# A change to a kernel

A Trainium2 kernel in raw Bass. Each change is traced through the code before it is run; then its result is given, and at the end why.

## The inputs

From the reference program:

~~~python
kernel_name = 'mk_adaln_ffn_d2_seqx_r8_a4fa26'
~~~

The reference program's inputs, by name, type and shape:

~~~text
x: float32 [4, 256, 128]
cond_1024: float32 [4, 128]
L0_cond_w_q: float32 [128, 128]
L0_cond_b_q: float32 [128]
L0_cond_w_k: float32 [128, 128]
L0_cond_b_k: float32 [128]
L0_cond_w_v: float32 [128, 128]
L0_cond_b_v: float32 [128]
L0_cond_w_o: float32 [128, 128]
L0_cond_b_o: float32 [128]
L0_cond_w_f1: float32 [128, 512]
L0_cond_b_f1: float32 [512]
L0_cond_w_f2: float32 [512, 128]
L0_cond_b_f2: float32 [128]
L0_cond_w_ada: float32 [128, 768]
L0_cond_b_ada: float32 [768]
L0_ffn_gate_w: float32 [64, 128]
L0_ffn_gate_bias: float32 [64]
L0_ffn_We_gate: float32 [64, 128, 64]
L0_ffn_We_up: float32 [64, 128, 64]
L0_ffn_We_down: float32 [64, 64, 128]
L0_ffn_Ws_gate: float32 [128, 64]
L0_ffn_Ws_up: float32 [128, 64]
L0_ffn_Ws_down: float32 [64, 128]
L1_cond_base_up: float32 [128, 128]
L1_cond_base_down: float32 [128, 128]
L1_cond_ln_gamma: float32 [128]
L1_cond_ln_beta: float32 [128]
L1_cond_W1: float32 [128, 128]
L1_cond_bias1: float32 [128]
L1_cond_W2: float32 [128, 4096]
L1_cond_bias2: float32 [4096]
L1_ffn_w_gate: float32 [384, 128]
L1_ffn_w_up: float32 [384, 128]
L1_ffn_w_down: float32 [128, 384]
~~~

## The kernel

This version passes the check below. Parts that the changes do not touch are left out, as marked.

~~~python
import math
from contextlib import ExitStack
import numpy as np
import concourse.bass as bass
from concourse import mybir
F32 = mybir.dt.float32
F32R = mybir.dt.float32r
I32 = mybir.dt.int32
ALU = mybir.AluOpType
ACT = mybir.ActivationFunctionType
X = mybir.AxisListType.X
EPS = 1e-7
MAX_TANH = float(np.float32(1.0 - 1e-5))
A_MAX = math.atanh(MAX_TANH)
# ... lines 15 to 17 left out
RSQRT_GUESS = float(0x5F3759DF)
INV_SQRT_LEAD = 0.2740593615314377
# ... lines 20 to 25 left out
def program(nc, a, out, cw_dram):
    x_d = a["x"].rearrange("b s d -> (b s) d")
    B, S, D = a["x"].shape
    TOK = B * S
    P = 128
    NT = TOK // P
# ... lines 32 to 34 left out
    FF = a["L0_cond_w_f1"].shape[1]
    KF = FF // P
    NE = a["L0_ffn_gate_w"].shape[0]
    NG = 8
    EG = NE // NG
# ... lines 40 to 44 left out
    BLK = 32
    HALF = 512
    PAIRS = NE // 2
    RING = 4
    WS = 4
    LAG = 3
# ... lines 51 to 56 stand in the diff
            return ctx.enter_context(nc.sbuf_tensor(name, shape, dt))
        sems = {}
        def sem(name):
            if name not in sems:
                sems[name] = ctx.enter_context(nc.semaphore(name))
            return sems[name]
        PS = ctx.enter_context(nc.psum_tensor("PS", [P, 8, HALF], F32))
        ident = sb("ident", [P, P])
        ones = sb("ones", [P, P])
        magic = sb("magic", [P, 1])
        magic_neg = sb("magic_neg", [P, 1])
# ... lines 68 to 79 left out
        w_f1 = sb("w_f1", [P, FF])
        FW = sb("FW", [P, KF, 2 * D + 1])
        GF = sb("GF", [P, 3 * D + 2])
        b_f2 = sb("b_f2", [P, D])
        gate_w = sb("gate_w", [NE, D])
        gate_wT = sb("gate_wT", [P, NE])
        gate_b = sb("gate_b", [P, NE])
# ... lines 87 to 104 left out
        uT = sb("uT", [P, TOK])
        xT = sb("xT", [P, TOK])
        SQ = sb("SQ", [P, 3 * NT * D])
# ... lines 108 to 110 left out
        pexp = sb("pexp", [P, 4, 2 * HALF])
# ... lines 112 to 114 left out
        st = sb("st", [P, 64, NT])
# ... lines 116 to 118 left out
        nh = sb("nh", [P, 4, 3 * NT * NH + 3 * NT])
        ar, wv, x1, tmp = (pexp[:, i, :].rearrange("p (t d) -> p t d", t=NT) for i in range(4))
        w2 = BIG2[:, :]
        qs = BIG1[:, 0, :].rearrange("p (t h c d) -> p t h c d", t=NT, h=NH, c=4)
        ks = BIG1[:, 1, :].rearrange("p (t h c d) -> p t h c d", t=NT, h=NH, c=4)
# ... lines 124 to 132 stand in the diff
        tb = SQ[:, 2 * HALF:4 * HALF].rearrange("p (s n) -> p s n", s=2)
        hb = SQ[:, 4 * HALF:6 * HALF].rearrange("p (s n) -> p s n", s=2)
        hsplit = qkT[:, :, :, :, :].rearrange("p a b g n -> p (a b g n)")\
            .rearrange("p (s c n) -> p s c n", s=4, c=2)
        hTs = sb("hTs", [P, 2, TOK], F32R)
# ... lines 138 to 145 stand in the diff
        c_cond = sb("c_cond", [B, D])
        csq = sb("csq", [B, D])
        cst = sb("cst", [B, 16])
        cT = sb("cT", [P, B])
        hcT = sb("hcT", [P, B])
        nhf = nh[:, :, :].rearrange("p a n -> p (a n)")
        low = nhf[:, 0:HALF].rearrange("p (k b r) -> p k b r", k=4, b=B)
        lowT = nhf[:, HALF:2 * HALF].rearrange("p (k n) -> p k n", k=4)
        oaf = o_acc[:, :, :, :].rearrange("p t h c -> p (t h c)")
        down_e = oaf[:, 0:HALF].rearrange("p (b n) -> p b n", b=B)
        up_e = oaf[:, HALF:2 * HALF].rearrange("p (b n) -> p b n", b=B)
# ... lines 157 to 161 left out
        gateI, upI, g2I, sgI = (v.bitcast(I32) for v in (gateF, upF, g2F, sgF))
        midT = ar[:, :, :].rearrange("p t d -> p (t d)")
# ... lines 164 to 166 left out
        res = ar
        table_scratch = sb("table_scratch", [P, 1])
# ... lines 169 to 183 left out
        HT = 4
        W = HT * NH
        def qk_parts(n, k):
            tiles = slice(HT * n, HT * n + HT)
# ... lines 188 to 191 left out
        def head_values(n, k):
            hr = 3 * (W + HT)
            f = nh[:, 1, n * hr + k * W:n * hr + (k + 1) * W].unsqueeze(2).to_broadcast([P, W, HD])
            return qkv[:, k, HT * n:HT * n + HT, :].rearrange("p t (h d) -> p (t h) d", d=HD), f
        def v_rows(n):
            return vs[:, HT * n:HT * n + HT, :, 0:HD].rearrange("p t h d -> p (t h) d")
# ... lines 198 to 208 left out
        def pair_mix(sp, j, e0):
            for k in range(2):
                sp.dma_start(ringc[64 * k:64 * k + 64, j, :],
                             cw_dram[bass.ds(e0 + k, 1), :].to_broadcast([64, TOK]))\
                    .then_inc(sem(f"mix_loaded{j}"), 16)
        @block.sync
        def _(sp):
# ... lines 216 to 253 left out
            sp.wait_ge(sem("cwT_ready"), 4)
            sp.dma_start(cw_dram[0:2 * RING, :], cwT[0:2 * RING, :]).then_inc(sem("cw_first"), 16)
            sp.dma_start(cw_dram[2 * RING:NE, :], cwT[2 * RING:NE, :]).then_inc(sem("cw_stored"), 16)
# ... lines 257 to 260 left out
            with sp.Fori(0, PAIRS // RING - 1) as it:
                for j in range(RING):
                    sp.wait_ge(sem("w_split"), RING * it + j + 1)
                    pair_weights(sp, j, 2 * (RING * (it + 1) + j))
                    sp.wait_ge(sem("h_done"), 2 * (RING * it + j + 1))
# ... lines 266 to 272 left out
        def _(pool):
            G = nc.gpsimd
            G.memset(ident[:, :], 0.0).then_inc(sem("pool_a"), 1)
            G.memset(ones[:, :], 1.0).then_inc(sem("ones_ready"), 1)
            G.memset(magic[:, :], ROUND).then_inc(sem("ones_ready"), 1)
            G.memset(magic_neg[:, :], -ROUND).then_inc(sem("ones_ready"), 1)
# ... lines 279 to 311 left out
            pool.wait_ge(sem("ar_ready"), NT)
            G.memset(low, 0.0).then_inc(sem("low_zero"), 1)
            def split_low(p, j):
                pool.wait_ge(sem("w_high"), p + 1)
                G.tensor_tensor(wsplit[:, j, :, 1, :], ringw[:, j, :, :], wsplit[:, j, :, 0, :].bitcast(F32),
                                ALU.subtract).then_inc(sem("w_split"), 1)
# ... lines 318 to 331 left out
        def _(pe):
# ... lines 333 to 341 left out
            T.transpose(PS[:, 5, 0:B], cond[:, :], ident[0:B, 0:B]).then_inc(sem("condT_mm"), 1)
# ... lines 343 to 354 left out
            T.transpose(PS[:, 5, P:P + NE], gate_w[:, :], ident[0:NE, 0:NE]).then_inc(sem("bup_mm"), 1)
# ... lines 356 to 380 left out
            def qk_transposes(n):
                t, src = n // 2, (qs, ks)[n % 2]
                pe.wait_ge(sem(("qks_ready", "qks_second")[t // HT]), n % 2 + 1)
# ... lines 384 to 428 left out
            T.transpose(PS[:, 1, 0:B], c_cond[:, :], ident[0:B, 0:B]).then_inc(sem("cT_mm"), 1)
# ... lines 430 to 462 left out
            def wo(n):
                pe.wait_ge(sem("ohT_ready"), n + 1)
                for t in range(HT * n, HT * n + HT):
                    m = T.matmul(PS[:, 2 + n, (t % 4) * P:(t % 4 + 1) * P], uT[:, t * P:(t + 1) * P], w_o[:, :],
# ... lines 467 to 471 left out
            for k in range(KF):
                m = T.transpose(PS[:, 4, k * P:(k + 1) * P], w_f1[:, k * P:(k + 1) * P], ident[:, :])
# ... lines 474 to 476 left out
            for i in range(9):
                m = T.transpose(PS[:, 5 + i // 4, (i % 4) * P:(i % 4 + 1) * P], q_w[:, i, :], ident[:, :])
            m.then_inc(sem("wqT_mm"), 1)
            def keep_clock(bank, count):
                for _ in range(count):
                    T.matmul(PS[:, bank, :], ident[:, :], w_f1[:, :], start=True, stop=True)
            keep_clock(3, 2)
# ... lines 484 to 494 left out
            pe.wait_ge(sem("ar_ready"), NT)
# ... lines 496 to 507 left out
            for n in range(2):
                pe.wait_ge(sem(("uT_ready", "uT_second")[n]), 4)
                T.matmul(PS[:, 2 + n, :], gram, uT[:, n * HALF:(n + 1) * HALF], start=True, stop=True)\
                    .then_inc(sem("y_mm"), 1)
            row_norms(1)
            for t in range(NT):
                if t % 4 == 0:
                    pe.wait_ge(sem("z_ready"), t // 4 + 1)
                m = T.matmul(PS[:, 7, t:t + 1], SQ[:, TOK + t * P:TOK + (t + 1) * P], ones[:, 0:1],
# ... lines 517 to 525 stand in the diff
            m.then_inc(sem("lowT_mm"), 1)
            pe.wait_ge(sem("lowT_ready"), 1)
            pe.wait_ge(sem("ar_ready"), NT + 1)
            for b in range(B):
                r0 = 32 * b
                T.matmul(PS[:, 4 + b, 0:P], lowT[r0:r0 + R, 2, :], lowT[r0:r0 + R, 3, :], start=True, stop=True)
# ... lines 532 to 537 stand in the diff
                if t % 4 == 0:
                    pe.wait_ge(sem("hT_ready"), t // 4 + 1)
                m = T.matmul(PS[:, 4, t * NE:(t + 1) * NE], hT[:, t * P:(t + 1) * P], gate_wT[:, :],
                             start=True, stop=True)
            m.then_inc(sem("route_mm"), 1)
            pe.wait_ge(sem("ld_sh"), 48)
            for par in range(2):
                tok = slice(par * HALF, (par + 1) * HALF)
                T.matmul(PS[0:64, par, :], ws_gate[:, :], hT[:, tok], start=True, stop=True).then_inc(sem("gate_mm"), 1)
                T.matmul(PS[0:64, 2 + par, :], ws_up[:, :], hT[:, tok], start=True, stop=True)\
# ... lines 548 to 554 left out
            def gate_up(q, par, j, first=False):
                x = hTs[:, :, par * HALF:(par + 1) * HALF]
                pe.wait_ge(sem("silu_done"), q - 1)
                three_pass(PS[:, par, :], wsplit[:, j, 0, :, :], x, P, True, True).then_inc(sem("gate_mm"), 1)
                pe.wait_ge(sem("t_done"), q - 1)
                three_pass(PS[:, 2 + par, :], wsplit[:, j, 1, :, :], x, P, True, True).then_inc(sem("up_mm"), 1)
            def down(q, slot, par, j, stop=False):
                pe.wait_ge(sem("lo_done"), q - 1)
                three_pass(PS[:, 4 + par, :], wsplit[:, j, 2, :, :], hsplit[:, slot, :, :], P, False, stop, True)\
                    .then_inc(sem("down_mm"), 1)
            UNITS = 2 * PAIRS
            STEP = 8
            pe.wait_ge(sem("hTs_low"), 2)
            pe.wait_ge(sem("w_split"), 1)
            for r in range(2):
                gate_up(r + 2, r, 0)
            for par in range(2):
# ... lines 572 to 581 stand in the diff
                    if turn > 0:
                        pe.wait_ge(sem("cwT_ready"), 2 * turn - 1 + n)
                    for t in range(HT):
                        c = slice(t * P, (t + 1) * P)
                        if experts is None:
                            m = T.transpose(PS[0:NE, 6 + n, c], tmp[:, HT * n + t, 0:NE], ident[:, :])
                        else:
                            for i, e in enumerate(experts):
                                m = T.matmul(PS[64 * i:64 * i + 64, 6 + n, c],
# ... lines 591 to 607 stand in the diff
                        pe.wait_ge(sem("w_split"), STEP // 2 * it + (k + LAG) // 2 + 1)
                    gate_up(STEP * it + k + LAG + 2, (k + LAG) % 2, (k + LAG) // 2 % WS)
                    down(STEP * it + k + 2, k % 4, k % 2, k // 2 % WS)
            for k in range(STEP):
                r = UNITS - STEP + k
                if k + LAG < STEP:
                    if (k + LAG) % 2 == 0:
                        pe.wait_ge(sem("w_split"), (r + LAG) // 2 + 1)
                    gate_up(r + LAG + 2, (k + LAG) % 2, (k + LAG) // 2 % WS)
                down(r + 2, k % 4, k % 2, k // 2 % WS, stop=(k >= STEP - 2))
# ... lines 618 to 632 left out
            for t in range(NT):
                m = T.transpose(PS[:, 4 + t // 4, (t % 4) * P:(t % 4 + 1) * P], x1T[:, t * P:(t + 1) * P], ident[:, :])
                if t % 4 == 3:
                    m.then_inc(sem("x1tok_mm"), 1)
            def spread_max(i):
                pe.wait_ge(sem("pmax_ready"), i + 1)
                T.transpose(PS[:, 7, (i % 4) * P:(i % 4 + 1) * P], gmx[:, i:i + 1].to_broadcast([P, P]), ident[:, :])\
                    .then_inc(sem("max_mm"), 1)
            def keep_clock(count):
                for _ in range(count):
                    T.matmul(PS[:, 6, :], ident[:, :], x1T[:, 0:HALF], start=True, stop=True)
            keep_clock(2)
            spread_max(0)
            keep_clock(2)
            for n in range(2 * MI):
# ... lines 648 to 651 left out
                T.matmul(PS[:, n, :], q_wT[:, 3 + n // 2, :], cq[:, n % 2 * HALF:(n % 2 + 1) * HALF],
                         start=True, stop=True).then_inc(sem("g_mm"), 1)
            for n in range(2 * MI):
                pe.wait_ge(sem("g_copied"), n // 2 + 1)
                T.matmul(PS[:, n, :], q_wT[:, n // 2, :], cq[:, n % 2 * HALF:(n % 2 + 1) * HALF],
# ... lines 657 to 659 left out
            for i in (2, 3, 4):
                spread_max(i)
                if i == 3:
                    keep_clock(7)
            for m in range(MI):
                pe.wait_ge(sem("oq_ready"), m + 1 + (m > 0))
                for t in range(NT):
                    if m == 0 and t == HT:
# ... lines 668 to 673 left out
        def _(act):
            A = nc.scalar
            def copy_out(dst, bank, mm, value, done):
                act.wait_ge(sem(mm), value)
                A.activation(dst, PS[:, bank, :], ACT.Copy).then_inc(sem(done), 1)
            def tile_squares(src, region, row, done, ready):
                for t in range(NT):
                    act.wait_ge(sem(ready[0]), ready[1] + t)
                    A.activation(SQ[:, region * TOK + t * D:region * TOK + (t + 1) * D], src[:, t, :], ACT.Square,
                                 accum_out=st[:, row, t:t + 1]).then_inc(sem(done), 1)
# ... lines 684 to 686 left out
            A.activation(condT[:, :], PS[:, 5, 0:B], ACT.Copy).then_inc(sem("condT_ready"), 1)
            def norm_logs(k):
                act.wait_ge(sem("clipped_ready"), k + 1)
                A.activation(st[:, 8, :], st[:, 7, :], ACT.Ln, bias=ones[:, 0:1]).then_inc(sem("ln_ready"), 1)
                A.activation(st[:, 9, :], st[:, 7, :], ACT.Ln, bias=ones[:, 0:1], scale=-1.0)\
                    .then_inc(sem("ln_ready"), 1)
            def modulated(k):
# ... lines 694 to 699 left out
                A.activation(SQ[:, 0:HALF], uT[:, 0:HALF], ACT.Square).then_inc(sem("squ_ready"), 1)
# ... lines 701 to 707 left out
            A.activation(base_upT[:, :], PS[:, 5, 0:P], ACT.Copy).then_inc(sem("bup_ready"), 1)
            A.activation(gate_wT[:, :], PS[:, 5, P:P + NE], ACT.Copy).then_inc(sem("bup_ready"), 1)
# ... lines 710 to 716 left out
            A.activation(cT[:, :], PS[:, 1, 0:B], ACT.Copy).then_inc(sem("cT_ready"), 1)
            for k in range(2):
                act.wait_ge(sem("qk_scaled"), k + 1)
                v, hi, lo = qk_parts(0, k)
                A.activation(hi.bitcast(F32R), v, ACT.Copy).then_inc(sem("qk_high"), 1)
            def second_high(k):
                act.wait_ge(sem("second_scaled"), k + 1)
                v, hi, lo = qk_parts(1, k)
                A.activation(hi.bitcast(F32R), v, ACT.Copy).then_inc(sem("second_high"), 1)
            for n in range(2):
                act.wait_ge(sem("gates_mm"), n + 1)
                A.activation(gates[:, 2 * n:2 * n + 2, :, :].rearrange("p b g n -> p (b g n)"), PS[:, 6 + n, :],
                             ACT.Copy).then_inc(sem("gates_ready"), 1)
            act.wait_ge(sem("hc_mm"), 1)
            A.activation(hcT[:, :], PS[:, 1, 16:16 + B], ACT.Gelu, bias=bias1[:, 0:1]).then_inc(sem("hcT_ready"), 1)
            def head_squares(n):
                act.wait_ge(sem("on_ready"), n + 1)
                A.activation(SQ[:, n * HALF:(n + 1) * HALF],
                             ohs[:, n * W:(n + 1) * W, :].rearrange("p n d -> p (n d)"), ACT.Square)\
                    .then_inc(sem("sqo_ready"), 1)
            for n in range(B * NH // 2):
# ... lines 738 to 740 left out
                A.activation(pexp[:, n % 4, :], PS[:, 2 * (n % 2):2 * (n % 2) + 2, :].rearrange("p a n -> p (a n)"),
# ... lines 742 to 746 left out
            def row_sums(k, n):
                for t in range(HT * n, HT * n + HT):
                    act.wait_ge(sem("ar_ready"), NT * k + t + 1)
                    A.activation(SQ[:, t * D:(t + 1) * D], ar[:, t, :], ACT.Square, accum_out=st[:, 18, t:t + 1])\
                        .then_inc(sem("sqar_ready"), 1)
            def gated_sums(k, n):
                act.wait_ge(sem("wv_ready"), 2 * k + n + 1)
                for t in range(HT * n, HT * n + HT):
                    A.activation(SQ[:, TOK + t * D:TOK + (t + 1) * D], wv[:, t, :], ACT.Square,
                                 accum_out=st[:, 19, t:t + 1]).then_inc(sem("sqwv_ready"), 1)
            def angles(k):
                act.wait_ge(sem("na_ready"), k + 1)
                A.activation(st[:, 24, :], st[:, 23, :], ACT.Tanh).then_inc(sem("tanh_ready"), 1)
            def scaled(k):
                act.wait_ge(sem("gyro_ready"), 2 * k + 1)
                for t in range(SCALED, NT):
                    A.activation(tmp[:, t, :], (xt, x1)[k][:, t, :], ACT.Copy, scale=st[:, 27, t:t + 1])\
                        .then_inc(sem("scaled_second"), 1)
            copy_out(uT[:, 0:HALF], 0, "ohT_mm", 1, "ohT_ready")
            head_squares(1)
            act.wait_ge(sem("foldT_mm"), 1)
            A.activation(FW[:, :, 0:D], PS[:, 4, :].rearrange("p (k n) -> p k n", k=KF), ACT.Copy)\
                .then_inc(sem("foldT_ready"), 1)
            A.activation(table_scratch[:, :], magic_neg[:, :], ACT.Tanh)
            row_sums(0, 0)
            copy_out(uT[:, HALF:TOK], 1, "ohT_mm", 2, "ohT_ready")
# ... lines 773 to 775 left out
            angles(0)
            act.wait_ge(sem("wqT_mm"), 1)
            A.activation(q_wT[:, :, :].rearrange("p k n -> p (k n)"),
                         PS[:, 5:8, :].rearrange("p a n -> p (a n)")[:, 0:9 * P], ACT.Copy)\
                .then_inc(sem("wqT_ready"), 1)
            act.wait_ge(sem("fold_mm"), 1)
            A.activation(GF[:, :], PS[:, 0, 0:3 * D + 2], ACT.Copy).then_inc(sem("fold_ready"), 1)
            scaled(0)
            norm_logs(1)
            modulated(1)
# ... lines 786 to 806 stand in the diff
            act.wait_ge(sem("route_mm"), 1)
            A.activation(RT[:, 0:NT * NE], PS[:, 4, :], ACT.Sigmoid).then_inc(sem("logits_read"), 1)
# ... lines 809 to 819 stand in the diff
                act.wait_ge(sem("cwT_mm"), mm)
                A.activation(dst[:, n * HALF:(n + 1) * HALF], PS[0:parts, 6 + n, :], ACT.Copy)\
                    .then_inc(sem("cwT_ready"), 1)
            UNITS = 2 * PAIRS
            STEP = 8
# ... lines 825 to 856 stand in the diff
            high(UNITS - 1, 1, 3)
            for n in range(2):
                act.wait_ge(sem("mid_mm"), n + 1)
                A.activation(midT[:, n * HALF:(n + 1) * HALF], PS[:, n, :], ACT.Gelu).then_inc(sem("mid_ready"), 1)
            for n in range(2):
                act.wait_ge(sem("x1tok_mm"), n + 1)
                A.activation(flat(x1tok)[:, n * HALF:(n + 1) * HALF], PS[:, 4 + n, :], ACT.Copy)\
# ... lines 864 to 867 left out
            rounded(cq[:, HALF:TOK], cF[:, HALF:TOK], 0).then_inc(sem("rounded"), 1)
            for m in range(MI - 1):
                act.wait_ge(sem("g_max"), m + 1)
                A.activation(gateF[:, m, :], up_banks(m), ACT.Copy).then_inc(sem("g_copied"), 1)
            A.activation(table_scratch[:, :], magic[:, :], ACT.Sigmoid)
            def whole(dst, src, i):
                return A.activation(dst, src, ACT.Copy, scale=qsc[:, i, 1:2])
# ... lines 875 to 877 left out
            for m in range(2):
# ... lines 879 to 882 left out
                A.activation(sgF[:, m, :], gateI[:, m, :], ACT.Sigmoid, scale=qsc[:, 1, 2:3]).then_inc(sem("rounded"), 1)
                act.wait_ge(sem("rounded"), 3 + 2 * m)
                A.activation(sgI[:, m, :], sgF[:, m, :], ACT.Copy, scale=65536.0).then_inc(sem("sig_ready"), 1)
            act.wait_ge(sem("g_copied"), MI)
            A.activation(sgF[:, 2, :], gateI[:, 2, :], ACT.Sigmoid, scale=qsc[:, 1, 2:3]).then_inc(sem("rounded"), 1)
            act.wait_ge(sem("rounded"), 6)
            A.activation(sgI[:, 2, :], sgF[:, 2, :], ACT.Copy, scale=65536.0).then_inc(sem("sig_ready"), 1)
            act.wait_ge(sem("qsc_ready"), 3)
            def two_steps(dst, src, i, count):
                rounded(dst, src, i).then_inc(sem("rounded"), 1)
                act.wait_ge(sem("rounded"), count)
                A.activation(dst, dst, ACT.Identity, bias=magic_neg[:, 0:1]).then_inc(sem("rounded"), 1)
# ... lines 895 to 904 left out
        def _(dve):
            V = nc.vector
            steps = [0]
            def step(ins):
                steps[0] += 1
                ins.then_inc(sem("dve_step"), 1)
                dve.wait_ge(sem("dve_step"), steps[0])
            def go(ins):
                steps[0] += 1
                ins.then_inc(sem("dve_step"), 1)
            def settle():
                dve.wait_ge(sem("dve_step"), steps[0])
            def tell(ins, name, value):
                ins.then_inc(sem(name), 1)
# ... lines 919 to 924 left out
            def quartic(scale):
                lead = (INV_SQRT_LEAD * scale) ** 0.25
                return lead, [(lead * b, lead * lead * c) for b, c in INV_SQRT_QUADS]
            def rsqrt_square(y, s, t, scale, read=None):
                step(V.scalar_tensor_tensor(t, y, quartic(scale)[0], y, ALU.mult, ALU.mult))
                ins = V.tensor_tensor(t, t, s, ALU.mult)
# ... lines 931 to 938 left out
            def rsqrt_finish(y, t, w, scale):
                (b0, c0), (b1, c1) = quartic(scale)[1]
                dve.wait_ge(sem("dve_step"), steps[0] - 1)
# ... lines 942 to 949 left out
            def clamp_factor(r, n2, t, read=None):
                rsqrt(r, n2, t, A_MAX, read)
                step(V.tensor_scalar(r, r, 1.0, None, ALU.min))
# ... lines 953 to 959 left out
            def hyper_norm(k, src):
# ... lines 961 to 966 left out
                first = steps[0] - NT
                for t in range(NT):
                    dve.wait_ge(sem("dve_step"), first + t + 1)
# ... lines 970 to 1052 left out
            def head_norms(n):
                dve.wait_ge(sem("sqh_ready"), HT * (n + 1))
# ... lines 1055 to 1103 left out
            def head_outputs(n, part):
                h = slice(n * W, (n + 1) * W)
                tiles = slice(HT * n, HT * n + HT)
                rs, n2, fh, sc = (nh[:, i, h] for i in range(4))
# ... lines 1108 to 1140 left out
            def first_clamp(part):
                r, n2, t, w = (st[:, i, 0:HT] for i in (14, 15, 16, 45))
# ... lines 1143 to 1166 left out
            def half(n):
                return slice(HT * n, HT * n + HT)
            def projected_rows(n):
                dve.wait_ge(sem("ld_o"), 32)
                dve.wait_ge(sem("wo_mm"), n + 1)
                for t in range(HT * n, HT * n + HT):
                    V.scalar_tensor_tensor(ar[:, t, :], PS[:, 2 + n, (t % 4) * P:(t % 4 + 1) * P],
                                           st[:, 14, t:t + 1], b_o[:, :], ALU.mult, ALU.add).then_inc(sem("ar_ready"), 1)
            def gated_rows(k, n):
                dve.wait_ge(sem("ar_ready"), NT * k + HT * (n + 1))
                V.tensor_tensor(wv[:, half(n), :].rearrange("p (b i) d -> p b i d", b=2),
                                ar[:, half(n), :].rearrange("p (b i) d -> p b i d", b=2),
                                gates[:, 2 * n:2 * n + 2, k, :].unsqueeze(2).to_broadcast([P, 2, TB, D]),
                                ALU.mult).then_inc(sem("wv_ready"), 1)
# ... lines 1181 to 1184 left out
            clamp_factor(st[:, 14, half(1)], st[:, 15, half(1)], st[:, 16, half(1)])
            dve.wait_ge(sem("gates_ready"), 2)
            gated_rows(0, 0)
            projected_rows(1)
            gated_rows(0, 1)
            def gyro(k, src, dst):
                s = st
                go(V.tensor_scalar(s[:, 28, :], s[:, 3, :], -float(D), 1.0, ALU.mult, ALU.add))
                for t in range(NT):
                    if t % HT == 0:
                        dve.wait_ge(sem("wv_ready"), 2 * k + t // HT + 1)
                    go(V.scalar_tensor_tensor(SQ[:, 2 * TOK + t * D:2 * TOK + (t + 1) * D], src[:, t, :], 1.0,
# ... lines 1197 to 1199 left out
                settle()
                rsqrt(s[:, 20:22, :], s[:, 18:20, :], s[:, 32:34, :])
                go(V.tensor_tensor(s[:, 23, :], s[:, 19, :], s[:, 21, :], ALU.mult))
                step(V.tensor_scalar(s[:, 22, :], s[:, 20, :], A_MAX, 1.0, ALU.mult, ALU.min))
# ... lines 1204 to 1209 left out
                go(V.tensor_tensor(s[:, 26, :], s[:, 24, :], s[:, 24, :], ALU.mult))
                go(V.tensor_tensor(s[:, 25, :], s[:, 25, :], s[:, 24, :], ALU.mult))
# ... lines 1212 to 1214 left out
                go(V.tensor_scalar(s[:, 29, :], s[:, 29, :], 1.0, EPS, ALU.add, ALU.max))
                go(V.scalar_tensor_tensor(s[:, 27, :], s[:, 25, :], 2.0, s[:, 26, :], ALU.mult, ALU.add))
                go(V.tensor_tensor(s[:, 28, :], s[:, 28, :], s[:, 22, :], ALU.mult))
                settle()
# ... lines 1219 to 1222 left out
                for t in range(SCALED):
                    go(V.tensor_scalar(tmp[:, t, :], src[:, t, :], s[:, 27, t:t + 1], None, ALU.mult))
                settle()
# ... lines 1226 to 1233 left out
            for n in range(2):
                h = slice(n * HALF, (n + 1) * HALF)
                dve.wait_ge(sem("y_mm"), n + 1)
                V.tensor_tensor(SQ[:, TOK + n * HALF:TOK + (n + 1) * HALF], PS[:, 2 + n, :], uT[:, h], ALU.mult)\
                    .then_inc(sem("z_ready"), 1)
            norm_clamp(1)
# ... lines 1240 to 1261 stand in the diff
                dve.wait_ge(sem("hTs_high"), n + 1)
                V.tensor_tensor(hTs[:, 1, h], hT[:, h], hTs[:, 0, h].bitcast(F32), ALU.subtract)\
                    .then_inc(sem("hTs_low"), 1)
            def product(q, par, m, dst, done):
                dve.wait_ge(sem("up_mm"), q + 1)
                dve.wait_ge(sem("silu_done"), q + 1)
                V.tensor_tensor(dst, sil[0:m, par, :], PS[0:m, 2 + par, :], ALU.mult).then_inc(sem(done), 1)
            def shared_product(q):
# ... lines 1270 to 1279 stand in the diff
            prob = RT[:, 0:NTE]
            biased = RT[:, NTE:2 * NTE]
            step(V.tensor_tensor(biased.rearrange("p (t e) -> p t e", t=NT), prob.rearrange("p (t e) -> p t e", t=NT),
                                 gate_b[:, :].unsqueeze(1).to_broadcast([P, NT, NE]), ALU.add))
            G8 = NT * NG
            grp = biased.rearrange("p (g e) -> p g e", e=EG)
            a1 = RT[:, 2 * NTE:2 * NTE + G8 * 4].rearrange("p (g e) -> p g e", e=4)
            b1 = RT[:, 3 * NTE:3 * NTE + G8 * 4].rearrange("p (g e) -> p g e", e=4)
            go(V.tensor_tensor(a1, grp[:, :, 0:4], grp[:, :, 4:8], ALU.max))
            step(V.tensor_tensor(b1, grp[:, :, 0:4], grp[:, :, 4:8], ALU.min))
            for w in (2, 1):
                t1 = RT[:, 4 * NTE:4 * NTE + G8 * w].rearrange("p (g e) -> p g e", e=w)
                go(V.tensor_tensor(t1, a1[:, :, 0:w], a1[:, :, w:2 * w], ALU.min))
                go(V.tensor_tensor(b1[:, :, 0:w], b1[:, :, 0:w], b1[:, :, w:2 * w], ALU.max))
                step(V.tensor_tensor(a1[:, :, 0:w], a1[:, :, 0:w], a1[:, :, w:2 * w], ALU.max))
                step(V.tensor_tensor(b1[:, :, 0:w], b1[:, :, 0:w], t1, ALU.max))
# ... lines 1296 to 1301 left out
            step(V.tensor_tensor(gs[:, :, 0:NG], a1[:, :, 0].rearrange("p (t g) -> p t g", t=NT),
                                 b1[:, :, 0].rearrange("p (t g) -> p t g", t=NT), ALU.add))
            for t in range(NT):
                go(V.max(m8[:, t, :], gs[:, t, 0:NG]))
            settle()
            step(V.memset(m8[:, :, TOPG:8], -BIG))
            shared_product(1)
            for t in range(NT):
                go(V.match_replace(gr[:, t, :], m8[:, t, :], gs[:, t, :], 2 * BIG))
            settle()
            step(V.tensor_scalar(gr, gr, 2 * BIG, -BIG, ALU.not_equal, ALU.mult))
# ... lines 1313 to 1326 stand in the diff
            step(V.tensor_reduce(st[:, 30, :], rest, X, ALU.add))
            step(V.tensor_scalar(st[:, 30, :], st[:, 30, :], 1e-20, None, ALU.add))
            step(V.reciprocal(st[:, 31, :], st[:, 30, :]))
# ... lines 1330 to 1364 stand in the diff
            def absmax(dst, src):
                return V.tensor_reduce(dst, src, X, ALU.max, apply_absolute_value=True)
            NUQ = 2 + 2 * PAIRS
            for n in range(2):
                dve.wait_ge(sem("down_mm"), NUQ - 1 + n)
                h = slice(n * HALF, (n + 1) * HALF)
                tell(V.tensor_tensor(x1T[:, h], xT[:, h], PS[:, 4 + n, :], ALU.add), "x1T_ready", n + 1)
            for n in range(2):
                dve.wait_ge(sem("ad_mm"), n + 1)
                h = slice(n * HALF, (n + 1) * HALF)
# ... lines 1375 to 1396 left out
            round_own(cq[:, 0:HALF], cF[:, 0:HALF], 0)
            integers(cq[:, 0:HALF], cq[:, 0:HALF]).then_inc(sem("cq_ready"), 1)
            dve.wait_ge(sem("rounded"), 1)
            integers(cq[:, HALF:TOK], cq[:, HALF:TOK]).then_inc(sem("cq_ready"), 1)
# ... lines 1401 to 1470 left out
~~~

## The check

Each version is built for the chip and then run in the instruction-level simulator with its race detector on. The run must end, and the outputs must be finite and agree with the reference within bounds. A version can fail by a data race, a semaphore race, a deadlock, NaN or inf, wrong values, a read of memory that it has not written, or a refusal by the build. The simulator fills memory that was never written with NaN and refuses most reads of bytes that still belong to an earlier tile.

## Change 1, to the kernel above

~~~diff
--- before.py
+++ after.py
@@ -51,6 +51,8 @@
     SCALED = 2
     SPREAD = 2
     AHEAD = 2
+    EARLY = 5
+    HOMES = 6
     ctx = ExitStack()
     with ctx:
         def sb(name, shape, dt=F32):
@@ -124,9 +126,9 @@
         vs = BIG2[:, :].rearrange("p (t h c) -> p t h c", t=NT, h=NH)
         gram, fold1, bsq = GF[:, 0:D], GF[:, 2 * D + 1:3 * D + 1], GF[:, 3 * D + 1:3 * D + 2]
         fold0_g = GF[:, D:2 * D + 1]
-        F2_BANKS = (4, 5, 0)
+        F2_BANKS = (4, 5, 0, 2)
         def f2_of(t, c0=0, c1=D):
-            return PS[:, F2_BANKS[t // 3], t % 3 * (D + 4) + c0:t % 3 * (D + 4) + c1]
+            return PS[:, F2_BANKS[t // 2], t % 2 * (D + 4) + c0:t % 2 * (D + 4) + c1]
         ringw = BIG1[:, 0, 0:RING * 3 * P].rearrange("p (s k n) -> p s k n", s=RING, k=3)
         ringc = BIG1[:, 1, :].rearrange("p (s n) -> p s n", s=RING)
         sil = SQ[:, 0:2 * HALF].rearrange("p (s n) -> p s n", s=2)
@@ -138,8 +140,10 @@
         wsplit = sb("wsplit", [P, WS, 3, 2, P], F32R)
         hmoe = u
         hT = uT
-        def mixed_home(par, first):
-            return hb[:, par, :] if first else PS[:, 6 + par, :]
+        def unit_home(r, par):
+            if isinstance(r, int) and r < HOMES:
+                return pexp[:, r // 2, par * HALF:(par + 1) * HALF]
+            return PS[:, 6 + par, :]
         cwT = gates[0:NE, :, :, :].rearrange("p b g n -> p (b g n)")
         ohs = qkv[:, 0, :, :].rearrange("p t (h d) -> p (t h) d", d=HD)
         RT = qkv[:, :, :, :].rearrange("p a t d -> p (a t d)")
@@ -517,9 +521,8 @@
                              start=True, stop=True)
             m.then_inc(sem("sums_mm"), 1)
             for t in range(NT):
-                m = T.matmul(f2_of(t, 0, D + 1), uT[:, t * P:(t + 1) * P], fold0_g, start=True, stop=True)
-                if t in (2, 5, 7):
-                    m.then_inc(sem("f2_mm"), 1)
+                T.matmul(f2_of(t, 0, D + 1), uT[:, t * P:(t + 1) * P], fold0_g, start=True, stop=True)\
+                    .then_inc(sem("f2_mm"), 1)
             for k in range(4):
                 m = T.transpose(PS[:, 6, k * P:(k + 1) * P], low[:, k, :, :].rearrange("p b r -> p (b r)"),
                                 ident[:, :])
@@ -532,6 +535,8 @@
                 m = T.matmul(PS[:, 4 + b, P:2 * P], lowT[r0:r0 + R, 1, :], lowT[r0:r0 + R, 0, :],
                              start=True, stop=True)
             m.then_inc(sem("eff_mm"), 1)
+            pe.wait_ge(sem("wv_ready"), 4)
+            keep_clock(3, 6)
             for n in range(2):
                 transposed(hmoe, "sum1_ready", n, "hT_mm", 4)
             for t in range(NT):
@@ -572,10 +577,13 @@
                 pe.wait_ge(sem("shared_done"), par + 1)
                 T.matmul(PS[:, 4 + par, :], ws_down[:, :], hb[0:64, par, :], start=True, stop=False,
                          skip_group_check=True).then_inc(sem("down_mm"), 1)
-            for r in range(2, LAG):
-                if r % 2 == 0:
-                    pe.wait_ge(sem("w_split"), r // 2 + 1)
+            def first_gate_up(r):
+                pe.wait_ge(sem("w_split"), r // 2 + 1)
                 gate_up(r + 2, r % 2, r // 2 % WS)
+            def first_down(r):
+                down(r + 2, r % 4, r % 2, r // 2 % WS)
+            for r in range(2, EARLY):
+                first_gate_up(r)
             def mixing(turn, experts):
                 for n in range(2):
                     pe.wait_ge(sem("cw_ready"), 1)
@@ -591,17 +599,19 @@
                                              tmp[:, HT * n + t, e:e + 1].to_broadcast([P, 64]), ident[:, :],
                                              start=True, stop=True)
                     m.then_inc(sem("cwT_mm"), 1)
-            for _ in range(4):
-                T.matmul(PS[:, 7, :], ident[:, :], w_f1[:, :], start=True, stop=True)
+            T.matmul(PS[:, 7, :], ident[:, :], w_f1[:, :], start=True, stop=True)
             mixing(0, (0, 1))
             mixing(1, None)
-            for k in range(STEP):
-                if (k + LAG) % 2 == 0:
-                    pe.wait_ge(sem("w_split"), (k + LAG) // 2 + 1)
-                gate_up(k + LAG + 2, (k + LAG) % 2, (k + LAG) // 2 % WS)
-                down(k + 2, k % 4, k % 2, k // 2 % WS)
-                if k == 0:
-                    mixing(2, (2, 3))
+            first_gate_up(5)
+            first_down(0)
+            mixing(2, (2, 3))
+            first_down(1)
+            first_gate_up(6)
+            first_down(2)
+            first_down(3)
+            for r in range(4, STEP):
+                first_gate_up(r + LAG)
+                first_down(r)
             with pe.Fori(1, UNITS // STEP - 1) as it:
                 for k in range(STEP):
                     if (k + LAG) % 2 == 0:
@@ -786,21 +796,23 @@
             act.wait_ge(sem("lowT_mm"), 1)
             A.activation(lowT[:, :, :].rearrange("p k n -> p (k n)"), PS[:, 6, :], ACT.Copy)\
                 .then_inc(sem("lowT_ready"), 1)
-            A.activation(table_scratch[:, :], magic_neg[:, :], ACT.Tanh)
+            A.activation(table_scratch[:, :], magic_neg[:, :], ACT.Sigmoid)
             for n in range(2):
                 row_sums(1, n)
                 gated_sums(1, n)
-            angles(1)
-            scaled(1)
-            for j in range(AHEAD):
+            def first_high(j):
                 act.wait_ge(sem(f"w_loaded{j}"), 48)
                 A.activation(wsplit[:, j, :, 0, :], ringw[:, j, :, :], ACT.Copy).then_inc(sem("w_high"), 1)
             act.wait_ge(sem("eff_mm"), 1)
             for i, eff in enumerate((down_e, up_e)):
                 A.activation(eff[:, :, :], PS[:, 4:8, i * P:(i + 1) * P], ACT.Copy).then_inc(sem("eff_copied"), 1)
+            first_high(0)
+            angles(1)
+            for j in range(1, RING):
+                first_high(j)
+            scaled(1)
             for n in range(2):
                 copy_out(hT[:, n * HALF:(n + 1) * HALF], n, "hT_mm", n + 1, "hT_ready")
-            for n in range(2):
                 act.wait_ge(sem("hT_ready"), n + 1)
                 A.activation(hTs[:, 0, n * HALF:(n + 1) * HALF], hT[:, n * HALF:(n + 1) * HALF], ACT.Copy)\
                     .then_inc(sem("hTs_high"), 1)
@@ -809,11 +821,11 @@
             def silu(q, par, m):
                 act.wait_ge(sem("gate_mm"), q + 1)
                 A.activation(sil[0:m, par, :], PS[0:m, par, :], ACT.Silu).then_inc(sem("silu_done"), 1)
-            def high(r, par, slot, wait_slot=True, first=False):
+            def high(r, par, slot, wait_slot=True):
                 act.wait_ge(sem("h_done"), r + 1)
                 if wait_slot:
                     act.wait_ge(sem("down_mm"), r - 1)
-                A.activation(hsplit[:, slot, 0, :], mixed_home(par, first), ACT.Copy).then_inc(sem("hi_done"), 1)
+                A.activation(hsplit[:, slot, 0, :], unit_home(r, par), ACT.Copy).then_inc(sem("hi_done"), 1)
             silu(0, 0, 64)
             silu(1, 1, 64)
             def mixing_copy(n, mm, dst, parts):
@@ -825,32 +837,39 @@
             def silu_routed(r, par):
                 act.wait_ge(sem("t_done"), r + 1)
                 silu(r + 2, par, P)
-            def split_high(p, nj, turn, wait_slot=True):
+            def split_high(p, nj, turn):
                 act.wait_ge(sem(f"w_loaded{nj}"), 48 * turn)
-                if wait_slot:
-                    act.wait_ge(sem("down_mm"), 2 * p)
+                act.wait_ge(sem("down_mm"), 2 * p)
                 A.activation(wsplit[:, nj, :, 0, :], ringw[:, nj, :, :], ACT.Copy).then_inc(sem("w_high"), 1)
-            def expert_units(it, first=False, last=False):
+            def expert_units(it, last=False):
                 for k in range(STEP):
                     j = k // 2
-                    if first and k == 2:
-                        silu_routed(2, 0)
-                        for n in range(2):
-                            mixing_copy(n, 1 + n, ringc[:, 0, :], P)
-                        high(0, 0, 0, wait_slot=False, first=True)
-                        for n in range(2):
-                            mixing_copy(n, 3 + n, cwT, NE)
-                        high(1, 1, 1, wait_slot=False, first=True)
-                        for n in range(2):
-                            mixing_copy(n, 5 + n, ringc[:, 1, :], P)
-                    else:
-                        silu_routed(STEP * it + k, k % 2)
-                    if not (first and k < 3):
-                        high(STEP * it + k - 1, (k - 1) % 2, (k - 1) % 4, wait_slot=not (first and k < 5))
+                    silu_routed(STEP * it + k, k % 2)
+                    high(STEP * it + k - 1, (k - 1) % 2, (k - 1) % 4)
                     if k % 2 == 1 and not (last and j >= RING - AHEAD):
-                        split_high(RING * it + j, (j + AHEAD) % RING, it + 1 + (j + AHEAD) // RING,
-                                   wait_slot=not (first and j < 2))
-            expert_units(0, first=True)
+                        split_high(RING * it + j, (j + AHEAD) % RING, it + 1 + (j + AHEAD) // RING)
+            def first_high_part(r):
+                high(r, r % 2, r % 4, wait_slot=r >= 4)
+            for r in range(EARLY):
+                silu_routed(r, r % 2)
+            for n in range(2):
+                mixing_copy(n, 1 + n, ringc[:, 0, :], P)
+            for r in range(2):
+                first_high_part(r)
+            for n in range(2):
+                mixing_copy(n, 3 + n, cwT, NE)
+            silu_routed(5, 1)
+            for n in range(2):
+                mixing_copy(n, 5 + n, ringc[:, 1, :], P)
+            first_high_part(2)
+            first_high_part(3)
+            silu_routed(6, 0)
+            split_high(2, 0, 2)
+            first_high_part(4)
+            silu_routed(7, 1)
+            first_high_part(5)
+            split_high(3, 1, 2)
+            first_high_part(6)
             with act.Fori(1, UNITS // STEP - 1) as it:
                 expert_units(it)
             expert_units(UNITS // STEP - 1, last=True)
@@ -1240,22 +1259,62 @@
             f1s = st[:, 44, :]
             dve.wait_ge(sem("sums_mm"), 1)
             step(V.tensor_tensor(f1s, PS[:, 7, 0:NT], st[:, 14, :], ALU.mult))
-            for t0, t1 in ((0, 3), (3, 6), (6, 8)):
-                dve.wait_ge(sem("f2_mm"), t0 // 3 + 1)
-                v = PS[:, F2_BANKS[t0 // 3], 0:3 * (D + 4)].rearrange("p (t n) -> p t n", n=D + 4)[:, 0:t1 - t0, D]
-                go(V.scalar_tensor_tensor(f1s[:, t0:t1], v, 2.0, f1s[:, t0:t1], ALU.mult, ALU.add))
-                for t in range(t0, t1):
-                    go(V.scalar_tensor_tensor(ar[:, t, :], f2_of(t), st[:, 14, t:t + 1], fold1, ALU.mult, ALU.add))
+            def f1_linear(t):
+                dve.wait_ge(sem("f2_mm"), t + 2)
+                v = PS[:, F2_BANKS[t // 2], 0:2 * (D + 4)].rearrange("p (t n) -> p t n", n=D + 4)[:, :, D]
+                go(V.scalar_tensor_tensor(f1s[:, t:t + 2], v, 2.0, f1s[:, t:t + 2], ALU.mult, ALU.add))
+            def f2_row(t):
+                dve.wait_ge(sem("f2_mm"), t // 2 * 2 + 2)
+                go(V.scalar_tensor_tensor(ar[:, t, :], f2_of(t), st[:, 14, t:t + 1], fold1, ALU.mult, ALU.add))
+            def f2_clamped(t):
+                V.scalar_tensor_tensor(ar[:, t, :], ar[:, t, :], st[:, 46, t:t + 1], b_f2[:, :], ALU.mult, ALU.add)\
+                    .then_inc(sem("ar_ready"), 1)
+            def f1_factor(n, between):
+                h = half(n)
+                n2, y, t, w = st[:, 40, h], st[:, 46, h], st[:, 47, h], st[:, 48, h]
+                lead, ((b0, c0), (b1, c1)) = quartic(A_MAX)
+                def link(i, ins):
+                    go(ins)
+                    made = steps[0]
+                    between(i)
+                    dve.wait_ge(sem("dve_step"), made)
+                link(0, V.tensor_tensor(f1s[:, h], f1s[:, h], st[:, 14, h], ALU.mult))
+                link(1, V.tensor_scalar(n2, f1s[:, h], bsq, 0.0, ALU.add, ALU.max))
+                link(2, V.tensor_scalar(y.bitcast(I32), n2.bitcast(I32), -0.5, RSQRT_GUESS, ALU.mult, ALU.add))
+                link(3, V.scalar_tensor_tensor(t, y, lead, y, ALU.mult, ALU.mult))
+                link(4, V.tensor_tensor(t, t, n2, ALU.mult))
+                go(V.scalar_tensor_tensor(w, t, b0, t, ALU.add, ALU.mult))
+                link(5, V.scalar_tensor_tensor(t, t, b1, t, ALU.add, ALU.mult))
+                link(6, V.scalar_tensor_tensor(y, w, c0, y, ALU.add, ALU.mult))
+                link(7, V.scalar_tensor_tensor(y, t, c1, y, ALU.add, ALU.mult))
+                link(8, V.tensor_scalar(y, y, 1.0, None, ALU.min))
+            def rows_meanwhile(i):
+                if i < 2:
+                    f2_row(i + 2)
+                elif i in (4, 6):
+                    f2_row(2 + i // 2)
+                elif i == 8:
+                    f2_row(6)
+            def clamped_meanwhile(i):
+                if i < HT:
+                    f2_clamped(i)
+                elif i == 6:
+                    gated_rows(1, 0)
+            f1_linear(0)
+            for t in range(2):
+                f2_row(t)
+            f1_linear(2)
             settle()
-            step(V.tensor_tensor(f1s, f1s, st[:, 14, :], ALU.mult))
-            step(V.tensor_scalar(st[:, 40, :], f1s, bsq, 0.0, ALU.add, ALU.max))
-            clamp_factor(st[:, 14, :], st[:, 40, :], st[:, 16, :])
+            f1_factor(0, rows_meanwhile)
+            f1_linear(4)
+            f1_linear(6)
+            f2_row(7)
             dve.wait_ge(sem("ld_f2"), 48)
-            for t in range(NT):
-                V.scalar_tensor_tensor(ar[:, t, :], ar[:, t, :], st[:, 14, t:t + 1], b_f2[:, :], ALU.mult, ALU.add)\
-                    .then_inc(sem("ar_ready"), 1)
-                if t % HT == HT - 1:
-                    gated_rows(1, t // HT)
+            settle()
+            f1_factor(1, clamped_meanwhile)
+            for t in range(HT, NT):
+                f2_clamped(t)
+            gated_rows(1, 1)
             gyro(1, x1, hmoe)
             for n in range(2):
                 h = slice(n * HALF, (n + 1) * HALF)
@@ -1270,10 +1329,10 @@
                 product(q, q, 64, hb[0:64, q, :], "shared_done")
                 dve.wait_ge(sem("shared_done"), q + 1)
                 V.memset(st[:, 42, :], 0.0).then_inc(sem("t_done"), 1)
-            def product_routed(r, par, first=False, wait_slot=True):
+            def product_routed(r, par, wait_slot=True):
                 if wait_slot:
                     dve.wait_ge(sem("lo_done"), r - 1)
-                product(r + 2, par, P, tb[:, par, :] if first else PS[:, 6 + par, :], "t_done")
+                product(r + 2, par, P, unit_home(r, par), "t_done")
             dve.wait_ge(sem("logits_read"), 1)
             dve.wait_ge(sem("ld_gb"), 16)
             NTE = NT * NE
@@ -1313,14 +1372,16 @@
             step(V.tensor_tensor(biased.rearrange("p (t g e) -> p t g e", t=NT, g=NG),
                                  biased.rearrange("p (t g e) -> p t g e", t=NT, g=NG),
                                  gr[:, :, 0:NG].unsqueeze(3).to_broadcast([P, NT, NG, EG]), ALU.add))
-            product_routed(0, 0, first=True, wait_slot=False)
+            product_routed(0, 0, wait_slot=False)
             cand = biased.rearrange("p (t e) -> p t e", t=NT)
             rest = RT[:, 2 * NTE:3 * NTE].rearrange("p (t e) -> p t e", t=NT)
             for t in range(NT):
                 go(V.max(m8[:, t, :], cand[:, t, :]))
+            product_routed(1, 1, wait_slot=False)
             settle()
             for t in range(NT):
                 go(V.match_replace(rest[:, t, :], m8[:, t, :], cand[:, t, :], 2 * BIG))
+            product_routed(2, 0, wait_slot=False)
             settle()
             step(V.scalar_tensor_tensor(rest, rest, 2 * BIG, prob.rearrange("p (t e) -> p t e", t=NT),
                                         ALU.is_equal, ALU.mult))
@@ -1330,35 +1391,52 @@
             step(V.tensor_scalar(st[:, 31, :], st[:, 31, :], ROUTE_SCALE, None, ALU.mult))
             V.tensor_tensor(tmp[:, :, 0:NE], rest, over_d(st[:, 31, :], NT, NE), ALU.mult)\
                 .then_inc(sem("cw_ready"), 1)
-            def low_part(r, par, slot, first=False):
+            def low_part(r, par, slot):
                 dve.wait_ge(sem("hi_done"), r + 1)
-                V.tensor_tensor(hsplit[:, slot, 1, :], mixed_home(par, first), hsplit[:, slot, 0, :].bitcast(F32),
+                V.tensor_tensor(hsplit[:, slot, 1, :], unit_home(r, par), hsplit[:, slot, 0, :].bitcast(F32),
                                 ALU.subtract).then_inc(sem("lo_done"), 1)
-            def mixed(r, par, j, first=False):
+            def mixed(r, par, j):
                 dve.wait_ge(sem("t_done"), r + 3)
-                V.tensor_tensor(mixed_home(par, first), tb[:, par, :] if first else PS[:, 6 + par, :],
+                V.tensor_tensor(unit_home(r, par), unit_home(r, par),
                                 ringc[:, j, par * HALF:(par + 1) * HALF], ALU.mult).then_inc(sem("h_done"), 1)
             UNITS = 2 * PAIRS
             STEP = 8
-            def expert_units(it, peeled=False):
+            def expert_units(it):
                 for k in range(STEP):
                     j, r = k // 2, STEP * it + k
-                    if peeled and k == 2:
-                        dve.wait_ge(sem("cwT_ready"), 5)
-                    if peeled and k == 3:
-                        dve.wait_ge(sem("cwT_ready"), 6)
-                    if not (peeled and k < 2):
-                        product_routed(r, k % 2, wait_slot=not (peeled and k < 4))
-                    if not (peeled and k < 1):
-                        low_part(r - 1, (k - 1) % 2, (k - 1) % 4, first=peeled and k <= 2)
-                    if peeled and k < 2:
-                        dve.wait_ge(sem("cwT_ready"), 1 + k)
-                    if not (peeled and j < SPREAD):
-                        dve.wait_ge(sem(f"mix_loaded{j}"), 32 * (it if j < SPREAD else it + 1))
-                    mixed(r, k % 2, j, first=peeled and k < 2)
-            product_routed(1, 1, first=True, wait_slot=False)
-            dve.wait_ge(sem("down_mm"), 2)
-            expert_units(0, peeled=True)
+                    product_routed(r, k % 2)
+                    low_part(r - 1, (k - 1) % 2, (k - 1) % 4)
+                    dve.wait_ge(sem(f"mix_loaded{j}"), 32 * (it if j < SPREAD else it + 1))
+                    mixed(r, k % 2, j)
+            def first_mixed(r):
+                j = r // 2
+                if j < SPREAD:
+                    dve.wait_ge(sem("cwT_ready"), (1, 2, 5, 6)[r])
+                else:
+                    dve.wait_ge(sem(f"mix_loaded{j}"), 32)
+                mixed(r, r % 2, j)
+            def first_low(r):
+                low_part(r, r % 2, r % 4)
+            product_routed(3, 1, wait_slot=False)
+            first_mixed(0)
+            first_mixed(1)
+            first_low(0)
+            first_low(1)
+            product_routed(4, 0, wait_slot=False)
+            product_routed(5, 1, wait_slot=False)
+            first_mixed(2)
+            first_mixed(3)
+            first_low(2)
+            first_low(3)
+            first_mixed(4)
+            product_routed(6, 0)
+            first_low(4)
+            first_mixed(5)
+            product_routed(7, 1)
+            first_low(5)
+            first_mixed(6)
+            first_low(6)
+            first_mixed(7)
             with dve.Fori(1, UNITS // STEP) as it:
                 expert_units(it)
             low_part(UNITS - 1, 1, 3)
~~~

### Trace

1. Hunks, in order.
   - Constants EARLY=5 and HOMES=6.
   - `F2_BANKS` becomes (4,5,0,2), two tiles per bank.
   - `unit_home` puts units 0..5 in `pexp[:, r // 2, ...]` and later units in PSUM bank 6+par.
   - PE: `f2_mm` counts every tile.
   - PE: a wait on `wv_ready` 4, then six clock matmuls into bank 3.
   - PE: units 2..4 start before the mixing, and the first eight units are written out.
   - ACT: table warm-up is Sigmoid, `first_high` covers all four slots, `hTs` is merged into the hT loop, the first turn is written out.
   - DVE: `f1_linear`, `f2_row`, `f1_factor`, `f2_clamped` on `st` rows 40 and 44 to 48.
   - DVE: routed products 0..3 move among the routing steps, and the first turn is written out with `first_mixed`, `first_low` and `product_routed`.

2. f2 banks. Two results of 129 columns at offsets 0 and 132 end at 261, below 512. Does bank 2 still hold y when t=6 writes it? The sums loop ran `pe.wait_ge(sem("z_ready"), t // 4 + 1)` up to 2, and z_ready 1 follows the DVE read of bank 2. The write is ordered.

3. Does `eff` overwrite banks 4 and 5 too early? PE waits for `ar_ready` NT+1, which is the first `f2_clamped(0)`. That call comes in `f1_factor(1, ...)`, after `f2_row(7)` and `settle()`. Rows read are 0,1; then 2,3 (i=0,1), 4 (i=4), 5 (i=6), 6 (i=8), 7: all eight. Closed.

4. `f1_factor` hazards. `link` waits for its own step after the interleaved instruction. The w step is issued before link 5, whose `made` value also covers w, so link 6 reads finished data. For the second half, `f1_linear(4)` and `f1_linear(6)` precede `settle()`. `f2_clamped(0..3)` reads `st` row 46 of half 0 and settled `ar` rows. `gated_rows(1, 0)` at i=6 waits for ar_ready NT+4, which was issued at i=0..3. Nothing is left open here.

5. Clock matmuls: wv_ready reaches 4 with `gated_rows(1, 1)`, whose inputs need nothing from PE past f2. Bank 3 was last read by z, covered by z_ready 2. `keep_clock(bank, count)` is still the definition in force at the call. No cycle appears.

6. `pexp` as homes. Rows 0, 1 and 2 are ar, wv and x1; tmp is row 3 and holds the mixing weights, so units 0..5 miss it. `gated_rows(1, n)` reads ar, and `gyro(1, x1, hmoe)` reads wv and x1, on DVE before the routing that precedes product 0. The lines that fill xT are left out. Both the routing step and `logits_read` follow hT, so the printed lines show no live reader.

7. Weight slots. `first_high` for j=0..3 gives w_high 4; the later calls are `split_high(2, 0, 2)` with down_mm 4 and `split_high(3, 1, 2)` with down_mm 6. Shared downs count 2 and unit r brings r+3, so 4 means unit 1 is done and slot 0 is free; 6 means unit 3 is done and slot 1 is free. Right. The initial sync loads are left out.

8. Early PE and DVE order. `gate_up(6,...)` for r=4 waits for t_done 5, reached by `product_routed(2, 0, wait_slot=False)`, which precedes `cw_ready`. Its up_mm 5 comes from r=2, needing t_done 3 from product 0. ACT `silu_routed(4)` needs t_done 5 and gate_mm 7, both available. Mixing 0 and mixing 1 follow, with cwT_ready 1 and 2 from ACT. `first_gate_up(5)` needs t_done 6, from product 3. This prefix advances.

9. Mixing 2: PE needs `down(2,...)`, lo_done 1, from `first_low(0)`. ACT copies 3 and 4, then runs silu 5, then copies 5 and 6. DVE passes products 4 and 5 without a slot wait, then `first_mixed(2)` on cwT_ready 5 and `first_mixed(3)` on 6. Banks 6 and 7 are therefore empty before product 6 writes bank 6.

10. The first product with its slot wait. `product_routed(r, par, wait_slot=True)` does `dve.wait_ge(sem("lo_done"), r - 1)`. The printed order on DVE is:
    - `first_low(0)`, `first_low(1)`: lo_done 2
    - `first_low(2)`, `first_low(3)`: lo_done 4
    - `first_mixed(4)`
    - `product_routed(6, 0)`: wait for lo_done 5
    - `first_low(4)`: would make it 5

    Does anything else raise lo_done? Its printed increment is in `low_part` on DVE, one per unit, and PE's `down` for unit r waits for r+1, so the count starts at 0 and has no offset.

11. Does the constant agree with steady state? In `expert_units`, product r precedes `low_part(r - 1)`, so lows 0..r-2 are done: r-1 counts. For r=8 the wait is 7 and lows 0..6 give 7. For the last unit 63 the wait is 62 and lows 0..61 give 62. In the peeled part, the low before product 6 is unit 3, one unit behind that pattern. Value 4 never meets 5.

12. Product 7 shows the same offset: wait 6, with lows 0..4 before it giving 5. This is not first.

13. What surrounds the stop: ACT passes `first_high_part(4)` since h_done 5 exists, so hi_done reaches 5. PE passes down 3 at lo_done 4, `first_gate_up(7)` waits for t_done 8 from product 5 and passes, then `first_down(4)` waits for lo_done 5. DVE is itself the only printed source of that count and is blocked in front of it. ACT then stops at `silu_routed(7)`: its t_done 8 is met, so it passes once gate_mm 10 arrives, and halts at h_done 6. The queue is in order; the Trainium skill gives VectorE as strict FIFO, so `first_low(4)` cannot pass the wait.

14. Weighing. Steps 2 to 9 yield no race, and the hidden lines (xT, initial loads) give only possible faults. The lo_done wait of step 10 is unsatisfiable on every schedule. The forecast is a hang at product 6, with DVE waiting for a count that only its own later instruction gives.

Verdict before the run: it deadlocks (chance of passing: 3 in 100).

### Result

The version deadlocked.

~~~text
DeadlockException: Deadlock detected!
simulate(): machine quiescent with 12 timeline(s) still parked — deadlock:
  Core 0: DVE waits for an instruction of its own.
  The program has branches, so an instruction said to be still to come may never run.
  Core 0: DVE is stuck at I-3063 (EventSemaphore, just before kernel.py:1327): lo_done (Sem219) is 4 and must be >= 5. DVE I-3066 (TensorTensor, kernel.py:1396) would add 1, but comes 2 instructions after this wait, on the same engine; 11 more instructions would add to it.
  Core 0: SP is stuck at I-3371 (FusedRegOps, just before kernel.py:215): h_done (Sem126) is 5 and must be >= 6. DVE I-3069 (TensorTensor, kernel.py:1400) would add 1, but comes 4 instructions after I-3063, where DVE is stuck; 10 more instructions would add to it.
  Core 0: ACT is stuck at I-1897 (EventSemaphore, just before kernel.py:828): h_done (Sem126) is 5 and must be >= 6. DVE I-3069 (TensorTensor, kernel.py:1400) would add 1, but comes 4 instructions after I-3063, where DVE is stuck; 10 more instructions would add to it.
  Core 0: PL is stuck at I-308 (TensorTensor, kernel.py:320): w_high (Sem146) is 5 and must be >= 6. ACT I-1901 (Activation, kernel.py:843) wou
~~~

## Trying a fix

Step 10 found it: the message's lo_done at 4, needing 5, is product 6's slot wait before `first_low(4)`; step 12 gives product 7's twin. Units 4 and 5 live in `pexp`, so both waits guard nothing; cwT_ready 5 and 6 already free banks 6 and 7.

~~~diff
--- before.py
+++ after.py
@@ -1430,8 +1430,8 @@
             first_low(3)
             first_mixed(4)
-            product_routed(6, 0)
+            product_routed(6, 0, wait_slot=False)
             first_low(4)
             first_mixed(5)
-            product_routed(7, 1)
+            product_routed(7, 1, wait_slot=False)
             first_low(5)
             first_mixed(6)
~~~

Both self-waits disappear; product 8 still waits for lo_done 7, which lows 0 to 6 supply. The mixing copies are ordered before products 6 and 7 by `first_mixed(2)` and `first_mixed(3)`, so banks 6 and 7 bring no new race. The remaining risk is a fault behind the stop, such as a left-out load or a later use of `pexp`; the printed counts into the loop agree, so passing is likely. Chance of passing: 86 in 100.

The patched version passed the check.

The run confirms that the patched version passes with both waits gone; it tested the two lines together and was not run on a chip. The patch cures the fault and gives up no overlap or other part of the change. The loop's products keep their slot wait, which the printed order meets, so no further printed place needs mending.

## Why change 1 failed

The deciding rule, an unreachable count on an in-order queue, comes from the code; the Trainium skill gives VectorE as strict FIFO. Before the change, product r came before low r-1 in the first turn too, so lows 0..r-2 gave exactly r-1. The rewrite moved lows 4 and 5 behind products 6 and 7 but kept the helper's count. A chip would hang too (not run).

The trace in hindsight. The forecast was right. Step 10 decided it by listing the DVE order. Step 11 rightly shows the count holds for r=8 and the last unit. Step 12's second fault is real in the printed order, and the patched version removes it. Step 13 agrees with the message about where ACT stands.

Two details of step 1 are false and do not bear on the verdict. The four new DVE helpers use `st` rows 14, 40, 44 and 46 to 48, and not row 45. Only products 0 to 2 stand among the routing steps, while `product_routed(3, 1, wait_slot=False)` comes after the instruction that raises `cw_ready`. Step 6 rested on left-out lines for `xT`, and step 7 left the initial loads open; the patched version's pass shows that neither fails the check. The pass also settles the bank reuse and early order of steps 2 to 9 for the simulator.

To carry over. When instructions are reordered around a wait for a count that only the waiting engine raises, such as the helper's `r - 1`, count the increments issued on that engine before each call; they must reach the count. If buffer homes change too, check whether the slot wait still guards any earlier use of the buffer.
